# A change to a kernel

A Trainium2 kernel in Tile for eight cores. Each change is traced through the code before it is run; then its result is given, and at the end why.

## The reference

~~~python
import numpy as np
import jax
import jax.numpy as jnp
def _softmax(x, axis=-1):
    return jax.nn.softmax(x, axis=axis)
def _gelu(x):
    return jax.nn.gelu(x, approximate=True)
def _silu(x):
    return jax.nn.silu(x)
def _sigmoid(x):
    return jax.nn.sigmoid(x)
def _layernorm(x, axis=-1, eps=1e-05):
    m = jnp.mean(x, axis=axis, keepdims=True)
    v = jnp.var(x, axis=axis, keepdims=True)
    return (x - m) / jnp.sqrt(v + eps)
def _scatter_add(tgt, idx, src, axis=0):
    return tgt.at[idx].add(src)
def _segment_sum(src, seg, n):
    return jax.ops.segment_sum(src, seg, n)
kernel_name = 'mk_adaln_d1_jaxref_r8_3d26af'
def setup_float32(seed: int=0):
    np.random.seed(seed)
    _w = jnp.asarray
    def _L0_attn_setup():
        import jax, jax.numpy as jnp
        import numpy as np
        NORM_EPS = 1e-06
        QK_SCALE = 1.0 / 128.0
        ROTARY_BASE = 1250
        INFTY_APPROX = 1e+30
        B, T, M, H, D = (2, 256, 128, 8, 128)
        def _rmsnorm(x, eps=NORM_EPS):
            ms = jnp.mean(jnp.square(x), axis=-1, keepdims=True)
            return x / jnp.sqrt(ms + eps)
        def _rope(x, base=ROTARY_BASE):
            length, width = (x.shape[-2], x.shape[-1])
            half = width // 2
            pos = jnp.arange(length, dtype=x.dtype)[:, None]
            freqs = jnp.power(jnp.asarray(base, x.dtype), -jnp.arange(half, dtype=x.dtype) / half)[None, :]
            rad = pos * freqs
            cos = jnp.cos(rad)[None, None]
            sin = jnp.sin(rad)[None, None]
            even, odd = jnp.split(x, 2, axis=-1)
            return jnp.concatenate([even * cos - odd * sin, even * sin + odd * cos], axis=-1)
        key = jax.random.key(0)
        ks = jax.random.split(key, 5)
        std = M ** (-0.5)
        return {'x': jax.random.normal(ks[0], (B, T, M), jnp.float32), 'wq': jax.random.normal(ks[1], (M, H, D), jnp.float32) * std, 'wk': jax.random.normal(ks[2], (M, H, D), jnp.float32) * std, 'wv': jax.random.normal(ks[3], (M, H, D), jnp.float32) * std, 'wo': jax.random.normal(ks[4], (H, D, M), jnp.float32) * std}
    _L0_attn_in = _L0_attn_setup()
    def _L0_ffn_setup():
        import jax, jax.numpy as jnp
        import numpy as np
        B, T, C = (2, 256, 128)
        E = 8
        K = 2
        DFF = 4 * C
        key = jax.random.key(0)
        ks = jax.random.split(key, 7)
        s_in = 1.0 / np.sqrt(C)
        s_ff = 1.0 / np.sqrt(DFF)
        return {'inputs': jax.random.normal(ks[0], (B, T, C), dtype=jnp.float32), 'Wr': jax.random.uniform(ks[1], (C, E), jnp.float32, -s_in, s_in), 'br': jax.random.uniform(ks[2], (E,), jnp.float32, -s_in, s_in), 'W1': jax.random.uniform(ks[3], (E, C, DFF), jnp.float32, -s_in, s_in), 'b1': jax.random.uniform(ks[4], (E, DFF), jnp.float32, -s_in, s_in), 'W2': jax.random.uniform(ks[5], (E, DFF, C), jnp.float32, -s_ff, s_ff), 'b2': jax.random.uniform(ks[6], (E, C), jnp.float32, -s_ff, s_ff)}
    _L0_ffn_in = _L0_ffn_setup()
    _L0_c = _w((lambda *s: np.random.randn(*s).astype(np.float32) * 0.05)(32, 128))
    _L0_wmod = _w((lambda *s: np.random.randn(*s).astype(np.float32) * 0.05)(128, 6 * 128) * 128 ** (-0.5))
    _d = {'L0_attn_x': _L0_attn_in['x'], 'L0_attn_wq': _L0_attn_in['wq'], 'L0_attn_wk': _L0_attn_in['wk'], 'L0_attn_wv': _L0_attn_in['wv'], 'L0_attn_wo': _L0_attn_in['wo'], 'L0_ffn_Wr': _L0_ffn_in['Wr'], 'L0_ffn_br': _L0_ffn_in['br'], 'L0_ffn_W1': _L0_ffn_in['W1'], 'L0_ffn_b1': _L0_ffn_in['b1'], 'L0_ffn_W2': _L0_ffn_in['W2'], 'L0_ffn_b2': _L0_ffn_in['b2'], 'L0_c': _L0_c, 'L0_wmod': _L0_wmod}
    _x0 = _d['L0_attn_x']
    _d['L0_attn_x'] = jax.random.normal(jax.random.fold_in(jax.random.key(0), 1), (32, 256, 128), dtype=_x0.dtype)
    del _x0
    return _d
def reference_float32(L0_attn_x, L0_attn_wq, L0_attn_wk, L0_attn_wv, L0_attn_wo, L0_ffn_Wr, L0_ffn_br, L0_ffn_W1, L0_ffn_b1, L0_ffn_W2, L0_ffn_b2, L0_c, L0_wmod):
    def _L0_attn_ref(x, wq, wk, wv, wo):
        import jax, jax.numpy as jnp
        import numpy as np
        NORM_EPS = 1e-06
        QK_SCALE = 1.0 / 128.0
        ROTARY_BASE = 1250
        INFTY_APPROX = 1e+30
        B, T, M, H, D = (2, 256, 128, 8, 128)
        def _rmsnorm(x, eps=NORM_EPS):
            ms = jnp.mean(jnp.square(x), axis=-1, keepdims=True)
            return x / jnp.sqrt(ms + eps)
        def _rope(x, base=ROTARY_BASE):
            length, width = (x.shape[-2], x.shape[-1])
            half = width // 2
            pos = jnp.arange(length, dtype=x.dtype)[:, None]
            freqs = jnp.power(jnp.asarray(base, x.dtype), -jnp.arange(half, dtype=x.dtype) / half)[None, :]
            rad = pos * freqs
            cos = jnp.cos(rad)[None, None]
            sin = jnp.sin(rad)[None, None]
            even, odd = jnp.split(x, 2, axis=-1)
            return jnp.concatenate([even * cos - odd * sin, even * sin + odd * cos], axis=-1)
        q = jnp.einsum('bim,mhd->bhid', x, wq)
        k = jnp.einsum('bim,mhd->bhid', x, wk)
        v = jnp.einsum('bim,mhd->bhid', x, wv)
        q = _rmsnorm(q)
        k = _rmsnorm(k)
        q = _rope(q)
        k = _rope(k)
        mult = jnp.asarray(QK_SCALE ** 0.5, q.dtype)
        s = jnp.einsum('bhid,bhjd->bhij', q * mult, k * mult)
        t = s.shape[-1]
        mask = (jnp.arange(t)[:, None] < jnp.arange(t)[None, :]).astype(s.dtype)
        s = s - jnp.asarray(INFTY_APPROX, s.dtype) * mask[None, None]
        p = jax.nn.softmax(s, axis=-1)
        o = jnp.einsum('bhij,bhjd->bhid', p, v)
        return jnp.einsum('bhid,hdm->bim', o, wo)
    def _L0_ffn_ref(inputs, Wr, br, W1, b1, W2, b2):
        import jax, jax.numpy as jnp
        import numpy as np
        B, T, C = (2, 256, 128)
        E = 8
        K = 2
        DFF = 4 * C
        scores = jax.nn.softmax(inputs @ Wr + br, axis=-1)
        _, top_idx = jax.lax.top_k(scores, K)
        mask = jax.nn.one_hot(top_idx, E, dtype=scores.dtype).sum(-2)
        masked = jnp.where(mask > 0, scores, -jnp.inf)
        weights = jax.nn.softmax(masked, axis=-1)
        hid = jax.nn.gelu(jnp.einsum('btc,ecd->bted', inputs, W1) + b1, approximate=False)
        expert_out = jnp.einsum('bted,edc->btec', hid, W2) + b2
        expert_out = jnp.where(jnp.isnan(expert_out), 0.0, expert_out)
        return jnp.einsum('bte,btec->btc', weights, expert_out)
    x = L0_attn_x
    mod = (_silu(L0_c) @ L0_wmod).reshape(L0_c.shape[0], 6, 1, -1)
    sa, ca, ga, sb, cb, gb = (mod[:, 0], mod[:, 1], mod[:, 2], mod[:, 3], mod[:, 4], mod[:, 5])
    ga = (2 * (ga >= 0) - 1) * jnp.maximum(jnp.abs(ga), 0.25)
    gb = (2 * (gb >= 0) - 1) * jnp.maximum(jnp.abs(gb), 0.25)
    h = _layernorm(x, axis=-1) * (1 + ca) + sa
    x = x + ga * _L0_attn_ref(h, L0_attn_wq, L0_attn_wk, L0_attn_wv, L0_attn_wo)
    h = _layernorm(x, axis=-1) * (1 + cb) + sb
    x = x + gb * _L0_ffn_ref(h, L0_ffn_Wr, L0_ffn_br, L0_ffn_W1, L0_ffn_b1, L0_ffn_W2, L0_ffn_b2)
    return x
_drawn_inputs = setup_float32
def setup_float32(seed=0):
    import zlib
    import numpy as np
    out = dict(_drawn_inputs(seed))
    spreads = {}
    factors = {'L0_attn_wq': 5.968,
     'L0_attn_wk': 5.999,
     'L0_ffn_br': 5.926,
     'L0_ffn_b1': 8.0,
     'L0_ffn_b2': 8.0}
    for name, (base, spread) in spreads.items():
        noise = np.random.default_rng([zlib.crc32(name.encode()), seed]).standard_normal(out[name].shape)
        drawn = base * np.exp(spread * noise) if base else spread * noise
        out[name] = jnp.asarray(drawn.astype(out[name].dtype))
    for name, factor in factors.items():
        out[name] = (out[name] * factor).astype(out[name].dtype)
    return out
def setup_inputs():
    return {k: jnp.asarray(v).astype(jnp.bfloat16) for k, v in setup_float32(0).items()}
def reference(**inputs):
    out = reference_float32(**{k: v.astype(jnp.float32) for k, v in inputs.items()})
    return jax.tree.map(lambda v: v.astype(jnp.bfloat16), out)
~~~

## The kernel

This version passes the check below. Lines that stand in the diff are not repeated here, as marked.

~~~python
import numpy as np
import ml_dtypes
import concourse.bass as bass
from concourse import mybir
BF = mybir.dt.bfloat16
F32 = mybir.dt.float32
ACT = mybir.ActivationFunctionType
ALU = mybir.AluOpType
AX = mybir.AxisListType
NB = 4
H = 8
EPS_LN = 1e-5
EPS_QK = 128 * 1e-6
SQ_POOL = 2
RM_POOL = 2
def input_shard_spec():
    ax = ("core_a", "core_b", "hbm")
    return {"L0_attn_x": (ax, None, None), "L0_c": (ax, None)}
def P8(h):
    return 512 * (h % 2) + 128 * (h // 2)
def P4(h):
    return 512 * (h % 2) + 256 * (h // 2 % 2)
def _consts():
    pos = np.arange(256, dtype=np.float64)[None, :]
    freq = 1250.0 ** (-np.arange(64, dtype=np.float64) / 64)[:, None]
    rad = pos * freq
    cos = np.tile(np.cos(rad), (2, 1))
    sin = np.tile(np.sin(rad), (2, 1))
    ident = np.eye(128)
    i = np.arange(128)
    neg = np.where(i[None, :] > i[:, None], -1e30, 0.0)
    half = np.zeros((128, 2))
    half[:64, 0] = 1
    half[64:, 1] = 1
    ones = np.ones((128, 128))
    big = np.concatenate([cos, sin, ident, neg, ones, half], axis=1)
    sel = np.zeros((8, 8, 128))
    for h in range(8):
        sel[h, h, :] = 1
    sel16 = np.zeros((16, 8, 128))
    for k in range(8):
        for a in range(2):
            sel16[2 * k + a, k, 64 * a : 64 * a + 64] = 1
    both = np.zeros((16, 2048))
    both[:8, :1024] = sel.reshape(8, 1024)
    both[:, 1024:] = sel16.reshape(16, 1024)
    return big.astype(ml_dtypes.bfloat16), both.astype(ml_dtypes.bfloat16)
def kernel(tc, ins, outs):
    nc = tc.nc
    x_d, c_d = ins["L0_attn_x"], ins["L0_c"]
    out_d = outs[0]
    big_np, sel_np = _consts()
    big_d = nc.inline_tensor(big_np, name="k_big")
    sel_d = nc.inline_tensor(sel_np, name="k_sel")
    CW = big_np.shape[1]
    from contextlib import ExitStack
    with ExitStack() as es:
# ... lines 58 to 94 stand in the diff
        w2_d = ins["L0_ffn_W2"][:, :, :].rearrange("e (t p) c -> p (e t) c", p=128)
        for g in range(2):
            nc.sync.dma_start(out=w1[:, 4 * g : 4 * g + 4, :], in_=w1_d[:, 4 * g : 4 * g + 4, :])
            nc.sync.dma_start(out=w2[:, 16 * g : 16 * g + 16, :], in_=w2_d[:, 16 * g : 16 * g + 16, :])
        cos = big[:, 0:256]
        sin = big[:, 256:512]
        ident = big[:, 512:640]
# ... lines 102 to 167 stand in the diff
            i = nc.scalar.activation(*args, **kw)
            phase["insts"].append(i.ins)
            if phase["gate"] is not None:
                tc.add_manual_dep(i.ins, phase["gate"].name, NS, reason="table phase")
            return i
        def table_phase(name):
            g = nc.scalar.preload_act_table_set(name)
            for i in phase["insts"]:
                tc.add_manual_dep(g.ins, i.name, NS, reason="table phase")
            if phase["gate"] is not None:
                tc.add_manual_dep(g.ins, phase["gate"].name, NS, reason="table phase")
            phase["gate"], phase["insts"] = g.ins, []
        def norm_stats(src, n, name):
            st = wp.tile([128, n, 6], F32, name=name + "_st")
            ag = wp.tile([128, n, 2], F32, name=name + "_ag")
            for t in range(n):
                nc.vector.bn_stats(st[:, t, :], src(t))
                nc.vector.bn_aggr(ag[:, t, :], st[:, t, :])
            ln = wp.tile([128, n], F32, name=name + "_ln")
            rs = wp.tile([128, n], F32, name=name + "_rs")
# ... lines 188 to 202 stand in the diff
            xe = wp.tile([128, n], F32, name="nw_x")
            nc.vector.tensor_scalar_add(xe[:], src, EPS_QK)
            hb = wp.tile([128, n], I32, name="nw_h")
            nc.vector.tensor_scalar(hb[:], xe[:].bitcast(I32), 1, None, op0=ALU.logical_shift_right)
            y = wp.tile([128, n], F32, name="nw_y")
            nc.vector.tensor_scalar(y[:].bitcast(I32), hb[:], -1.0, float(0x5F3759DF), op0=ALU.mult, op1=ALU.add)
            t = wp.tile([128, n], F32, name="nw_t")
            for k in range(2):
                nc.vector.tensor_tensor(t[:], y[:], y[:], op=ALU.mult)
                nc.vector.scalar_tensor_tensor(t[:], xe[:], -0.5, t[:], op0=ALU.mult, op1=ALU.mult)
                nc.vector.scalar_tensor_tensor(dst if k == 1 else y[:], t[:], 1.5, y[:], op0=ALU.add, op1=ALU.mult)
        x1 = cp.tile([128, 8, 128], F32, name="x1")
        h2T = cp.tile([128, 4, 256], BF, name="h2T")
        wgt = cp.tile([128, 8, 8], F32, name="wgt")
        wgtT = cp.tile([8, 8, 128], BF, name="wgtT")
# ... lines 218 to 234 stand in the diff
                        )
                    nc.scalar.copy(raw[:, s].rearrange("p e t -> p (e t)"), pq[:])
                if p < SQ_POOL:
# ... lines 238 to 243 stand in the diff
                        for e in range(2):
# ... lines 245 to 384 stand in the diff
            bc = lambda a: a.to_broadcast([128, 2, 8])
            fl = lambda a: a[:].rearrange("p t e -> p (t e)")
            ex = wp.tile([128, 2, 8], F32, name="ex")
            nc.vector.tensor_tensor(ex[:], lg[:], bc(top[:, :, 0:1]), op=ALU.subtract)
# ... lines 389 to 400 stand in the diff
            nc.vector.reciprocal(sm2[:], sm2[:])
            wslc = wgt[:, 2 * b : 2 * b + 2, :]
# ... lines 403 to 445 stand in the diff
            with tc.collective(replica_groups=[list(range(8))], shared_outs=[dst], sems=1) as cc:
                (recv,) = cc.sems
                inc = cc.remote_dma_broadcast_einops(dst, ob[:].rearrange("p t c -> p (t c)"), remote_sem=recv, repeat="R p f -> S p R f")
                cc.wait_inc(recv, inc, acquire=[dst])
# ... lines 450 to 470 stand in the diff
~~~

## The check

Each version is built for the chip and then run in the instruction-level simulator with its race detector on. The run must end, and the outputs must be finite and agree with the reference within bounds. A version can fail by a data race, a semaphore race, a deadlock, NaN or inf, wrong values, a read of memory that it has not written, or a refusal by the build. The simulator fills memory that was never written with NaN and refuses most reads of bytes that still belong to an earlier tile. Tile gives a tile its slot at its first write; tiles of one tag take their slots in the order in which the code first writes them, while other ready work may be reordered; a deadlock over slots is found when the kernel is built. The race detector takes semaphore waits and drains, with what follows from them, as order. Queue order serves between TensorE's matmuls and transposes, except in the row-tile case below; on another engine it does not order a compute instruction's write after an earlier compute instruction's read, whatever the distance. It also counts as data races, when nothing orders them, two engines on one PSUM bank and 32-partition quadrant, reads included; two matmuls from different row tiles of one tiling mode into one bank and quadrant; and two Pool instructions in which different Q7 cores both read or both write the same 16 partitions, the cores being counted from each operand's start partition. A wait on an engine's compute instruction covers its earlier compute instructions. Most reads of SBUF or PSUM bytes last written under another tensor's name are refused, padding included.

## Change 1, to the kernel above

~~~diff
--- before.py
+++ after.py
@@ -58,37 +58,38 @@
         cp = es.enter_context(tc.sbuf_pool(name="const", bufs=1))
         wp = es.enter_context(tc.sbuf_pool(name="work", bufs=2))
         pp = es.enter_context(tc.psum_pool(name="ps", bufs=1))
-        def ps_big(name, dt=F32):
-            return pp.tile([128, 1024 if dt == F32 else 2048], dt, name=name, tag="big", bufs=2)
-        def ps_small(name, dt=F32):
-            return pp.tile([128, 512 if dt == F32 else 1024], dt, name=name, tag="small", bufs=3)
-        x_sb = cp.tile([128, 8, 128], BF, name="x_sb")
-        nc.sync.dma_start(out=x_sb[:], in_=x_d[:, :, :].rearrange("b (t p) c -> p (b t) c", p=128))
+        def ps(tag, name, dt=F32):
+            w = 1024 if tag == "big" else 512
+            return pp.tile([128, w if dt == F32 else 2 * w], dt, name=name, tag=tag, bufs={"big": 2, "sa": 2, "ssq": 1, "sm": 1}[tag])
         c_sb = cp.tile([4, 128], BF, name="c_sb")
-        nc.scalar.dma_start(out=c_sb[:], in_=c_d[:, :])
+        nc.sync.dma_start(out=c_sb[:], in_=c_d[:, :])
         big = cp.tile([128, CW], BF, name="big")
         nc.scalar.dma_start(out=big[:], in_=big_d[:, :])
+        x_sb = cp.tile([128, 8, 128], BF, name="x_sb")
+        xs = x_d[:, :, :].rearrange("b (t p) c -> p (b t) c", p=128)
+        nc.sync.dma_start(out=x_sb[:, 0:4, :], in_=xs[:, 0:4, :])
         wmod = cp.tile([128, 768], BF, name="wmod")
         nc.sync.dma_start(out=wmod[:], in_=ins["L0_wmod"][:, :])
-        wraw = wp.tile([128, 2, 1024], BF, name="wraw", tag="hid")
-        nc.scalar.dma_start(out=wraw[:, 0, :], in_=ins["L0_attn_wq"][:, :, :].rearrange("m h d -> m (h d)"))
-        nc.sync.dma_start(out=wraw[:, 1, :], in_=ins["L0_attn_wk"][:, :, :].rearrange("m h d -> m (h d)"))
+        wraw = wp.tile([128, 2, 1024], BF, name="wraw", tag="hid", bufs=3)
+        nc.sync.dma_start(out=wraw[:, 0, :], in_=ins["L0_attn_wq"][:, :, :].rearrange("m h d -> m (h d)"))
+        nc.scalar.dma_start(out=wraw[:, 1, :], in_=ins["L0_attn_wk"][:, :, :].rearrange("m h d -> m (h d)"))
+        nc.sync.dma_start(out=x_sb[:, 4:8, :], in_=xs[:, 4:8, :])
         wv = cp.tile([128, 1024], BF, name="wv")
-        nc.scalar.dma_start(out=wv[:], in_=ins["L0_attn_wv"][:, :, :].rearrange("m h d -> m (h d)"))
+        nc.sync.dma_start(out=wv[:], in_=ins["L0_attn_wv"][:, :, :].rearrange("m h d -> m (h d)"))
         wo = cp.tile([128, 8, 128], BF, name="wo")
         nc.sync.dma_start(out=wo[:], in_=ins["L0_attn_wo"][:, :, :].rearrange("h d m -> d h m"))
         selb = cp.tile([16, 2048], BF, name="selb")
-        nc.scalar.dma_start(out=selb[:], in_=sel_d[:, :])
+        nc.sync.dma_start(out=selb[:], in_=sel_d[:, :])
         sel = selb[0:8, 0:1024]
         sel16 = selb[:, 1024:2048]
+        b1r = cp.tile([32, 128], BF, name="b1r")
+        nc.sync.dma_start(out=b1r[:], in_=ins["L0_ffn_b1"][:, :].rearrange("e (t p) -> (e t) p", p=128))
         wr = cp.tile([128, 8], BF, name="wr")
-        nc.scalar.dma_start(out=wr[:], in_=ins["L0_ffn_Wr"][:, :])
+        nc.sync.dma_start(out=wr[:], in_=ins["L0_ffn_Wr"][:, :])
         br = cp.tile([1, 8], BF, name="br")
-        nc.scalar.dma_start(out=br[:], in_=ins["L0_ffn_br"][None, :])
-        b1r = cp.tile([32, 128], BF, name="b1r")
-        nc.scalar.dma_start(out=b1r[:], in_=ins["L0_ffn_b1"][:, :].rearrange("e (t p) -> (e t) p", p=128))
+        nc.sync.dma_start(out=br[:], in_=ins["L0_ffn_br"][None, :])
         b2 = cp.tile([8, 128], BF, name="b2")
-        nc.scalar.dma_start(out=b2[:], in_=ins["L0_ffn_b2"][:, :])
+        nc.sync.dma_start(out=b2[:], in_=ins["L0_ffn_b2"][:, :])
         w1 = cp.tile([128, 8, 512], BF, name="w1")
         w2 = cp.tile([128, 32, 128], BF, name="w2")
         w1_d = ins["L0_ffn_W1"][:, :, :].rearrange("e c f -> c e f")
@@ -102,66 +103,79 @@
         neg = big[:, 640:768]
         ones = big[:, 768:896]
         half = big[:, 896:898]
+        eps_ln = cp.tile([128, 1], F32, name="eps_ln")
+        nc.vector.memset(eps_ln[:], EPS_LN)
+        eps_qk = cp.tile([128, 1], F32, name="eps_qk")
+        nc.vector.memset(eps_qk[:], EPS_QK)
         th = cp.tile([4, 128], F32, name="th")
         nc.scalar.activation(th[:], c_sb[:], ACT.Tanh, scale=0.5)
         sil = cp.tile([4, 128], F32, name="sil")
         nc.vector.tensor_scalar(sil[:], th[:], 1.0, 0.5, op0=ALU.add, op1=ALU.mult)
         silb = cp.tile([4, 128], BF, name="silb")
         nc.vector.tensor_tensor(silb[:], sil[:], c_sb[:], op=ALU.mult)
-        psc = ps_small("psc", BF)
+        psc = ps("sm", "psc", BF)
         nc.tensor.transpose(psc[:, 0:4], silb[:], ident[0:4, 0:4])
         sT = cp.tile([128, 4], BF, name="sT")
         nc.vector.tensor_copy(sT[:], psc[:, 0:4])
-        psm = ps_small("psm")
+        psm = ps("sm", "psm")
         for j in range(6):
             nc.tensor.matmul(psm[:, 4 * j : 4 * j + 4], lhsT=wmod[:, 128 * j : 128 * j + 128], rhs=sT[:], start=True, stop=True)
         modT = cp.tile([128, 6, 4], F32, name="modT")
         nc.vector.tensor_copy(modT[:].rearrange("p a b -> p (a b)"), psm[:, 0:24])
         for j in (1, 4):
             nc.vector.tensor_scalar_add(modT[:, j, :], modT[:, j, :], 1.0)
-        gate = cp.tile([128, 2, 4, 128], F32, name="gate")
-        psg = ps_big("psg")
-        for g, j in ((0, 2), (1, 5)):
-            for b in range(4):
-                nc.tensor.matmul(
-                    psg[:, g * 512 + b * 128 : g * 512 + b * 128 + 128],
-                    lhsT=sT[:, b : b + 1].to_broadcast([128, 128]),
-                    rhs=wmod[:, 128 * j : 128 * j + 128],
-                    start=True,
-                    stop=True,
-                )
-        gm = wp.tile([128, 1024], F32, name="gm", tag="pt0")
-        gflat = gate[:].rearrange("p g b c -> p (g b c)")
-        gneg = wp.tile([128, 1024], F32, name="gneg", tag="pt0")
-        nc.vector.tensor_scalar_max(gflat, psg[:], 0.25)
-        nc.vector.tensor_scalar_min(gneg[:], psg[:], -0.25)
-        nc.vector.tensor_scalar(gm[:], psg[:], 0.0, None, op0=ALU.is_ge)
-        nc.vector.tensor_tensor(gflat, gflat, gneg[:], op=ALU.subtract)
-        nc.vector.tensor_tensor(gflat, gflat, gm[:], op=ALU.mult)
-        nc.vector.tensor_tensor(gflat, gflat, gneg[:], op=ALU.add)
         wqk = cp.tile([128, 2, 4, 2, 2, 64], BF, name="wqk")
         for s in range(2):
             src = wraw[:, s, :].rearrange("m (p a e f) -> m e p a f", p=4, a=2, e=2)
             for e in range(2):
                 nc.gpsimd.tensor_copy(wqk[:, s, :, e, :, :], src[:, e])
-        psv = ps_small("psv", BF)
-        for h in range(8):
-            nc.tensor.transpose(psv[:, 128 * h : 128 * h + 128], wv[:, 128 * h : 128 * h + 128], ident)
-        wvT = wp.tile([128, 8, 128], BF, name="wvT", tag="ow")
-        nc.vector.tensor_copy(wvT[:].rearrange("p h m -> p (h m)"), psv[:])
-        psw = ps_big("psw")
-        for h in range(8):
-            nc.tensor.matmul(psw[:, 128 * h : 128 * h + 128], lhsT=wvT[:, h, :], rhs=wo[:, h, :], start=True, stop=True)
         wvo = cp.tile([128, 1024], BF, name="wvo")
-        nc.scalar.copy(wvo[:], psw[:])
-        psb = ps_small("psb", BF)
-        nc.tensor.transpose(psb[:, 0:32], b1r[:], ident[0:32, 0:32])
+        gate = cp.tile([128, 2, 4, 128], F32, name="gate")
         b1T = cp.tile([128, 32], F32, name="b1T")
-        nc.vector.tensor_copy(b1T[:], psb[:, 0:32])
-        eps_ln = cp.tile([128, 1], F32, name="eps_ln")
-        nc.vector.memset(eps_ln[:], EPS_LN)
-        eps_qk = cp.tile([128, 1], F32, name="eps_qk")
-        nc.vector.memset(eps_qk[:], EPS_QK)
+        def setup2():
+            psv = ps("sa", "psv", BF)
+            for h in range(8):
+                nc.tensor.transpose(psv[:, 128 * h : 128 * h + 128], wv[:, 128 * h : 128 * h + 128], ident)
+            wvT = wp.tile([128, 8, 128], BF, name="wvT", tag="ow", bufs=3)
+            nc.vector.tensor_copy(wvT[:].rearrange("p h m -> p (h m)"), psv[:])
+            yield
+            psw = ps("big", "psw")
+            for h in range(8):
+                nc.tensor.matmul(psw[:, 128 * h : 128 * h + 128], lhsT=wvT[:, h, :], rhs=wo[:, h, :], start=True, stop=True)
+            nc.scalar.copy(wvo[:], psw[:])
+            yield
+            g = cp.tile([128, 2, 4], F32, name="g_c")
+            gn = cp.tile([128, 2, 4], F32, name="g_n")
+            gm = cp.tile([128, 2, 4], F32, name="g_m")
+            src = modT[:, 2:6:3, :]
+            nc.vector.tensor_scalar_max(g[:], src, 0.25)
+            nc.vector.tensor_scalar_min(gn[:], src, -0.25)
+            nc.vector.tensor_scalar(gm[:], src, 0.0, None, op0=ALU.is_ge)
+            nc.vector.tensor_tensor(g[:], g[:], gn[:], op=ALU.subtract)
+            nc.vector.tensor_tensor(g[:], g[:], gm[:], op=ALU.mult)
+            nc.vector.tensor_tensor(g[:], g[:], gn[:], op=ALU.add)
+            ghi = cp.tile([128, 2, 4], BF, name="g_hi")
+            nc.vector.tensor_copy(ghi[:], g[:])
+            glo = cp.tile([128, 2, 4], BF, name="g_lo")
+            nc.vector.tensor_tensor(glo[:], g[:], ghi[:], op=ALU.subtract)
+            yield
+            psg = ps("big", "psg")
+            for j in range(2):
+                for b in range(4):
+                    for n, part in enumerate((ghi, glo)):
+                        nc.tensor.matmul(
+                            psg[:, j * 512 + b * 128 : j * 512 + b * 128 + 128],
+                            lhsT=part[:, j, b : b + 1].to_broadcast([128, 128]),
+                            rhs=ident,
+                            start=(n == 0),
+                            stop=(n == 1),
+                        )
+            nc.scalar.copy(gate[:].rearrange("p g b c -> p (g b c)"), psg[:])
+            yield
+            psb = ps("sm", "psb", BF)
+            nc.tensor.transpose(psb[:, 0:32], b1r[:], ident[0:32, 0:32])
+            nc.vector.tensor_copy(b1T[:], psb[:, 0:32])
+            yield
         NS = mybir.DependencyInfo(mybir.DependencyClass.NoSync, mybir.DependencyReason.DATA)
         phase = {"gate": None, "insts": []}
         def act_t(*args, **kw):
@@ -188,15 +202,15 @@
             act_t(ln[:], ag[:, :, 1], ACT.Ln, bias=eps_ln[:])
             act_t(rs[:], ln[:], ACT.Exp, scale=-0.5)
             return ag, rs
-        def norm_T(src, ag, rs, t0, b, jscale, jbias, dst, eng):
-            xn = wp.tile([128, 2, 128], BF, name="xn")
-            for t in range(2):
-                eng.tensor_scalar(xn[:, t, :], src(t), ag[:, t0 + t, 0:1], rs[:, t0 + t : t0 + t + 1], op0=ALU.subtract, op1=ALU.mult)
-            ps = ps_small("psT", BF)
-            for t in range(2):
-                nc.tensor.transpose(ps[:, 128 * t : 128 * t + 128], xn[:, t, :], ident)
+        def norm_T(src, ag, rs, t0, b, jscale, jbias, dst, tag, pt):
+            xn = wp.tile([128, 2, 128], BF, name="xn", tag=tag)
+            for t in range(2):
+                nc.vector.tensor_scalar(xn[:, t, :], src(t), ag[:, t0 + t, 0:1], rs[:, t0 + t : t0 + t + 1], op0=ALU.subtract, op1=ALU.mult)
+            pst = ps(pt, "psT", BF)
+            for t in range(2):
+                nc.tensor.transpose(pst[:, 128 * t : 128 * t + 128], xn[:, t, :], ident)
             nc.vector.tensor_scalar(
-                dst, ps[:, 0:256], modT[:, jscale, b : b + 1], modT[:, jbias, b : b + 1], op0=ALU.mult, op1=ALU.add
+                dst, pst[:, 0:256], modT[:, jscale, b : b + 1], modT[:, jbias, b : b + 1], op0=ALU.mult, op1=ALU.add
             )
         def rsqrt_dve(dst, src, n):
             I32 = mybir.dt.int32
@@ -218,17 +232,17 @@
         table_phase("natural_log_exp_and_others")
         ag1, rs1 = norm_stats(lambda t: x_sb[:, t, :], 8, "ln1")
         S = [dict() for _ in range(4)]
-        def stage_a(b):
+        def stage_a1(b):
             hT = wp.tile([128, 256], BF, name="hT", bufs=4)
-            norm_T(lambda t: x_sb[:, 2 * b + t, :], ag1, rs1, 2 * b, b, 1, 0, hT[:], nc.vector)
-            qk = wp.tile([128, 4, 2, 2, 256], BF, name="qk", bufs=4)
-            raws = []
-            ssq = pp.tile([128, 512], F32, name="ssq", tag="ssq", bufs=1)
+            norm_T(lambda t: x_sb[:, 2 * b + t, :], ag1, rs1, 2 * b, b, 1, 0, hT[:], "xa", "sa")
+            yield
+            ssq = ps("ssq", "ssq")
+            rots = []
             for p in range(4):
-                raw = wp.tile([128, 2, 2, 256], BF, name="raw", bufs=8)
+                raw = wp.tile([128, 2, 2, 256], BF, name="raw", bufs=4)
                 sq = wp.tile([128, 2, 2, 256], BF, name="sq", bufs=3)
                 for s in range(2):
-                    pq = ps_small("pq")
+                    pq = ps("sa", "pq")
                     for e in range(2):
                         nc.tensor.matmul(
                             pq[:, e * 256 : e * 256 + 256], lhsT=wqk[:, s, p, e].rearrange("m a f -> m (a f)"), rhs=hT[:], start=True, stop=True
@@ -238,6 +252,17 @@
                     nc.gpsimd.tensor_tensor(sq[:], raw[:], raw[:], op=ALU.mult)
                 else:
                     nc.scalar.activation(sq[:].rearrange("p s e t -> p (s e t)"), raw[:].rearrange("p s e t -> p (s e t)"), ACT.Square)
+                rv = raw[:].rearrange("p s e t -> p (s e) t")
+                cc = wp.tile([128, 4, 256], BF, name="cc")
+                ss = wp.tile([128, 4, 256], BF, name="ss")
+                nc.vector.tensor_tensor(cc[:], rv, cos.unsqueeze(1).to_broadcast([128, 4, 256]), op=ALU.mult)
+                nc.vector.tensor_tensor(ss[:], rv, sin.unsqueeze(1).to_broadcast([128, 4, 256]), op=ALU.mult)
+                rot = wp.tile([128, 2, 2, 256], BF, name="rot", bufs=8)
+                c4 = cc[:].rearrange("p (s e) t -> p s e t", s=2)
+                s4 = ss[:].rearrange("p (s e) t -> p s e t", s=2)
+                nc.vector.tensor_tensor(rot[:, :, 0, :], c4[:, :, 0, :], s4[:, :, 1, :], op=ALU.subtract)
+                nc.vector.tensor_tensor(rot[:, :, 1, :], c4[:, :, 1, :], s4[:, :, 0, :], op=ALU.add)
+                rots.append(rot)
                 for t in range(2):
                     for s in range(2):
                         col = ((t * 2 + s) * 4 + p) * 2
@@ -245,140 +270,110 @@
                             nc.tensor.matmul(
                                 ssq[:, col : col + 2], lhsT=sq[:, s, e, 128 * t : 128 * t + 128], rhs=half, start=(e == 0), stop=(e == 1)
                             )
-                raws.append(raw)
+                yield
+            S[b].update(hT=hT, ssq=ssq, rots=rots)
+        def stage_a2(b, newton=False):
+            hT, ssq, rots = S[b]["hT"], S[b]["ssq"], S[b]["rots"]
+            qk = wp.tile([128, 4, 2, 2, 256], BF, name="qk", bufs=3)
+            v = wp.tile([128, 2, 8, 128], BF, name="v", bufs=3)
+            S[b].update(qk=qk, v=v)
             r = wp.tile([128, 2, 2, 4, 2], BF, name="r")
             rflat = r[:].rearrange("p t s q a -> p (t s q a)")
-            if b < 2:
+            if newton:
+                rsqrt_dve(rflat, ssq[:, 0:32], 32)
+            else:
                 lnr = wp.tile([128, 32], F32, name="lnr")
                 act_t(lnr[:], ssq[:, 0:32], ACT.Ln, bias=eps_qk[:])
                 act_t(rflat, lnr[:], ACT.Exp, scale=-0.5)
-            else:
-                rsqrt_dve(rflat, ssq[:, 0:32], 32)
-            prt = ps_small("prt", BF)
+            def vpart(t):
+                for g in range(2):
+                    pv = ps("sa", "pv")
+                    nc.tensor.matmul(pv[:], lhsT=hT[:, 128 * t : 128 * t + 128], rhs=wvo[:, 512 * g : 512 * g + 512], start=True, stop=True)
+                    nc.scalar.copy(v[:, t, 4 * g : 4 * g + 4].rearrange("p h m -> p (h m)"), pv[:])
+            vpart(0)
+            yield
+            prt = ps("sa", "prt", BF)
             for t in range(2):
                 nc.tensor.transpose(prt[0:16, 128 * t : 128 * t + 128], r[:, t].rearrange("p s q a -> p (s q a)"), ident)
             rT = wp.tile([16, 256], BF, name="rT")
             nc.vector.tensor_copy(rT[:], prt[0:16, 0:256])
+            vpart(1)
+            yield
             for p in range(4):
-                rv = raws[p][:].rearrange("p s e t -> p (s e) t")
-                cc = wp.tile([128, 4, 256], BF, name="cc", bufs=3)
-                ss = wp.tile([128, 4, 256], BF, name="ss", bufs=3)
-                nc.vector.tensor_tensor(cc[:], rv, cos.unsqueeze(1).to_broadcast([128, 4, 256]), op=ALU.mult)
-                nc.vector.tensor_tensor(ss[:], rv, sin.unsqueeze(1).to_broadcast([128, 4, 256]), op=ALU.mult)
-                rot = wp.tile([128, 2, 2, 256], BF, name="rot", bufs=4)
-                c4 = cc[:].rearrange("p (s e) t -> p s e t", s=2)
-                s4 = ss[:].rearrange("p (s e) t -> p s e t", s=2)
-                nc.vector.tensor_tensor(rot[:, :, 0, :], c4[:, :, 0, :], s4[:, :, 1, :], op=ALU.subtract)
-                nc.vector.tensor_tensor(rot[:, :, 1, :], c4[:, :, 1, :], s4[:, :, 0, :], op=ALU.add)
-                prb = ps_small("prb")
+                prb = ps("sa", "prb")
                 for s in range(2):
                     k = s * 4 + p
                     nc.tensor.matmul(prb[:, 256 * s : 256 * s + 256], lhsT=sel16[:, 128 * k : 128 * k + 128], rhs=rT[:], start=True, stop=True)
                 rb = wp.tile([128, 2, 256], BF, name="rb", bufs=4)
                 nc.scalar.copy(rb[:].rearrange("p s t -> p (s t)"), prb[:])
                 eng = nc.gpsimd if p < RM_POOL else nc.vector
-                eng.tensor_tensor(qk[:, p], rot[:], rb[:].unsqueeze(2).to_broadcast([128, 2, 2, 256]), op=ALU.mult)
-            v = wp.tile([128, 2, 8, 128], BF, name="v", bufs=4)
-            for t in range(2):
-                pv = ps_big("pv")
-                for g in range(2):
-                    nc.tensor.matmul(
-                        pv[:, 512 * g : 512 * g + 512], lhsT=hT[:, 128 * t : 128 * t + 128], rhs=wvo[:, 512 * g : 512 * g + 512], start=True, stop=True
-                    )
-                nc.scalar.copy(v[:, t].rearrange("p h m -> p (h m)"), pv[:])
-            S[b].update(qk=qk, v=v)
+                eng.tensor_tensor(qk[:, p], rots[p][:], rb[:].unsqueeze(2).to_broadcast([128, 2, 2, 256]), op=ALU.mult)
+                yield
         def qs(b, h, e, lo, hi):
             a = 64 * (h % 2)
             return S[b]["qk"][a : a + 64, h // 2, 0, e, lo:hi]
         def ks(b, h, e, lo, hi):
             a = 64 * (h % 2)
             return S[b]["qk"][a : a + 64, h // 2, 1, e, lo:hi]
-        def stage_m(b):
-            mx = wp.tile([128, 2, 8], BF, name="mx")
-            u = ps_big("u0")
-            for g in range(2):
-                nc.tensor.matmul(u[:, 512 * g : 512 * g + 512], lhsT=ident, rhs=neg.unsqueeze(1).to_broadcast([128, 4, 128]), start=True, stop=False, skip_group_check=True)
-            for e in range(2):
-                for h in range(8):
-                    nc.tensor.matmul(u[:, P8(h) : P8(h) + 128], lhsT=qs(b, h, e, 0, 128), rhs=ks(b, h, e, 0, 128), start=False, stop=(e == 1), skip_group_check=True)
-            nc.vector.tensor_reduce(mx[:, 0, :].rearrange("p (k a) -> p a k", a=2), u[:].rearrange("p (a k j) -> p a k j", a=2, k=4), axis=AX.X, op=ALU.max, negate=True)
+        def stage_x(b):
+            v = S[b]["v"]
+            pt0 = wp.tile([128, 8, 256], BF, name="pt0")
+            pt1 = wp.tile([128, 8, 128], BF, name="pt1")
             for q in range(2):
-                u = ps_big("u1")
-                for g in range(2):
-                    nc.tensor.matmul(
-                        u[:, 512 * g : 512 * g + 512].rearrange("p (h j) -> p h j", h=2)[:, :, 128:256],
-                        lhsT=ident,
-                        rhs=neg.unsqueeze(1).to_broadcast([128, 2, 128]),
-                        start=True,
-                        stop=False,
-                        skip_group_check=True,
-                    )
+                u = ps("big", "w0")
                 for e in range(2):
                     for i in range(4):
                         h = 4 * q + i
-                        nc.tensor.matmul(u[:, P4(h) : P4(h) + 256], lhsT=qs(b, h, e, 128, 256), rhs=ks(b, h, e, 0, 256), start=False, stop=(e == 1), skip_group_check=True)
-                nc.vector.tensor_reduce(mx[:, 1, 4 * q : 4 * q + 4].rearrange("p (k a) -> p a k", a=2), u[:].rearrange("p (a k j) -> p a k j", a=2, k=2), axis=AX.X, op=ALU.max, negate=True)
-            pm = ps_small("pm", BF)
-            for t in range(2):
-                nc.tensor.transpose(pm[0:8, 128 * t : 128 * t + 128], mx[:, t, :], ident)
-            mT = wp.tile([8, 256], BF, name="mT", bufs=4)
-            nc.vector.tensor_copy(mT[:], pm[0:8, 0:256])
-            S[b]["mT"] = mT
-        def stage_x(b):
-            mT, v = S[b]["mT"], S[b]["v"]
-            pt0 = wp.tile([128, 8, 256], BF, name="pt0")
-            pt1 = wp.tile([128, 8, 128], BF, name="pt1")
-            for q in range(2):
-                u = ps_big("w0")
-                for i in range(4):
-                    h = 4 * q + i
-                    nc.tensor.matmul(u[:, P4(h) : P4(h) + 256], lhsT=sel[:, 128 * h : 128 * h + 128], rhs=mT[:], start=(i < 2), stop=False, skip_group_check=True)
-                for e in range(2):
-                    for i in range(4):
-                        h = 4 * q + i
-                        nc.tensor.matmul(u[:, P4(h) : P4(h) + 256], lhsT=ks(b, h, e, 0, 128), rhs=qs(b, h, e, 0, 256), start=False, stop=(e == 1), skip_group_check=True)
+                        nc.tensor.matmul(u[:, P4(h) : P4(h) + 256], lhsT=ks(b, h, e, 0, 128), rhs=qs(b, h, e, 0, 256), start=(e == 0 and i < 2), stop=(e == 1), skip_group_check=True)
                 act_t(pt0[:, 4 * q : 4 * q + 4, :].rearrange("p (k a) j -> p a k j", a=2), u[:].rearrange("p (a k j) -> p a k j", a=2, k=2), ACT.Exp)
                 nc.gpsimd.affine_select(
                     out=pt0[:, 4 * q : 4 * q + 4, 0:128], in_=pt0[:, 4 * q : 4 * q + 4, 0:128], compare_op=ALU.is_ge, fill=0.0, base=0, pattern=[[0, 4], [1, 128]], channel_multiplier=-1
                 )
-            u = ps_big("w1")
-            for h in range(8):
-                nc.tensor.matmul(u[:, P8(h) : P8(h) + 128], lhsT=sel[:, 128 * h : 128 * h + 128], rhs=mT[:, 128:256], start=(h < 2), stop=False, skip_group_check=True)
+                yield
+            u = ps("big", "w1")
             for e in range(2):
                 for h in range(8):
-                    nc.tensor.matmul(u[:, P8(h) : P8(h) + 128], lhsT=ks(b, h, e, 128, 256), rhs=qs(b, h, e, 128, 256), start=False, stop=(e == 1), skip_group_check=True)
+                    nc.tensor.matmul(u[:, P8(h) : P8(h) + 128], lhsT=ks(b, h, e, 128, 256), rhs=qs(b, h, e, 128, 256), start=(e == 0 and h < 2), stop=(e == 1), skip_group_check=True)
             act_t(pt1[:].rearrange("p (k a) j -> p a k j", a=2), u[:].rearrange("p (a k j) -> p a k j", a=2, k=4), ACT.Exp)
             nc.gpsimd.affine_select(out=pt1[:], in_=pt1[:], compare_op=ALU.is_ge, fill=0.0, base=0, pattern=[[0, 8], [1, 128]], channel_multiplier=-1)
+            yield
+            ows = []
             for t in range(2):
                 js = [(pt0[:, :, 128 * t : 128 * t + 128], 0)] + ([(pt1[:], 1)] if t else [])
-                pl = ps_small("pl")
-                po = ps_big("po")
+                pl = ps("sm", "pl")
+                po = ps("big", "po")
+                for h in range(8):
+                    for n, (pt, jt) in enumerate(js):
+                        nc.tensor.matmul(pl[:, h : h + 1], lhsT=pt[:, h, :], rhs=ones[:, 0:1], start=(n == 0), stop=(n == len(js) - 1))
                 for h in range(8):
                     for n, (pt, jt) in enumerate(js):
                         nc.tensor.matmul(po[:, 128 * h : 128 * h + 128], lhsT=pt[:, h, :], rhs=v[:, jt, h, :], start=(n == 0), stop=(n == len(js) - 1))
-                for h in range(8):
-                    for n, (pt, jt) in enumerate(js):
-                        nc.tensor.matmul(pl[:, h : h + 1], lhsT=pt[:, h, :], rhs=ones[:, 0:1], start=(n == 0), stop=(n == len(js) - 1))
                 rl = wp.tile([128, 8], F32, name="rl")
                 nc.vector.reciprocal(rl[:], pl[:, 0:8])
-                ow = wp.tile([128, 8, 128], BF, name="ow")
+                ow = wp.tile([128, 8, 128], BF, name="ow", bufs=3)
                 nc.vector.tensor_tensor(ow[:], po[:].rearrange("p (h m) -> p h m", h=8), rl[:].unsqueeze(2).to_broadcast([128, 8, 128]), op=ALU.mult)
-                pa = ps_small("pa")
+                ows.append(ow)
+                yield
+            pa = ps("sm", "pa")
+            for t in range(2):
                 for h in range(8):
-                    nc.tensor.matmul(pa[:, 0:128], lhsT=ident, rhs=ow[:, h, :], start=(h == 0), stop=(h == 7))
-                tmp = wp.tile([128, 128], F32, name="atmp")
-                nc.vector.tensor_tensor(tmp[:], pa[:, 0:128], gate[:, 0, b, :], op=ALU.mult)
-                nc.vector.tensor_tensor(x1[:, 2 * b + t, :], tmp[:], x_sb[:, 2 * b + t, :], op=ALU.add)
-        def stage_z(b):
+                    nc.tensor.matmul(pa[:, 128 * t : 128 * t + 128], lhsT=ident, rhs=ows[t][:, h, :], start=(h == 0), stop=(h == 7))
+            tmp = wp.tile([128, 2, 128], F32, name="atmp")
+            nc.vector.tensor_tensor(tmp[:], pa[:, 0:256].rearrange("p (t c) -> p t c", t=2), gate[:, 0, b, :].unsqueeze(1).to_broadcast([128, 2, 128]), op=ALU.mult)
+            nc.vector.tensor_tensor(x1[:, 2 * b : 2 * b + 2, :], tmp[:], x_sb[:, 2 * b : 2 * b + 2, :], op=ALU.add)
+            yield
             src = lambda t: x1[:, 2 * b + t, :]
             ag, rs = norm_stats(src, 2, "ln2")
-            norm_T(src, ag, rs, 0, b, 4, 3, h2T[:, b, :], nc.vector)
-            plg = ps_small("plg")
+            yield
+            norm_T(src, ag, rs, 0, b, 4, 3, h2T[:, b, :], "xz", "sm")
+            yield
+            plg = ps("sm", "plg")
             for t in range(2):
                 nc.tensor.matmul(plg[:, 8 * t : 8 * t + 8], lhsT=h2T[:, b, 128 * t : 128 * t + 128], rhs=wr[:], start=True, stop=False)
                 nc.tensor.matmul(plg[:, 8 * t : 8 * t + 8], lhsT=ones[0:1, :], rhs=br[:], start=False, stop=True)
             lg = wp.tile([128, 2, 8], F32, name="lg")
             nc.vector.tensor_copy(lg[:].rearrange("p t e -> p (t e)"), plg[:, 0:16])
+            yield
             top = wp.tile([128, 2, 8], F32, name="top")
             for t in range(2):
                 nc.vector.max(top[:, t, :], lg[:, t, :])
@@ -389,12 +384,14 @@
             act_t(fl(ex), fl(ex), ACT.Exp)
             mk = wp.tile([128, 2, 8], F32, name="mk")
             nc.vector.tensor_tensor(mk[:], lg[:], bc(top[:, :, 1:2]), op=ALU.is_ge)
+            yield
             sm = wp.tile([128, 2, 1], F32, name="sm")
             nc.vector.tensor_reduce(sm[:].rearrange("p t o -> p (t o)"), ex[:], axis=AX.X, op=ALU.add)
             nc.vector.reciprocal(sm[:], sm[:])
             ex2 = wp.tile([128, 2, 8], F32, name="ex2")
             nc.vector.scalar_tensor_tensor(ex2[:], ex[:], -1.0, bc(sm[:]), op0=ALU.add, op1=ALU.mult)
             act_t(fl(ex2), fl(ex2), ACT.Exp)
+            yield
             nc.vector.tensor_tensor(ex2[:], ex2[:], mk[:], op=ALU.mult)
             sm2 = wp.tile([128, 2, 1], F32, name="sm2")
             nc.vector.tensor_reduce(sm2[:].rearrange("p t o -> p (t o)"), ex2[:], axis=AX.X, op=ALU.add)
@@ -403,43 +400,54 @@
             nc.vector.tensor_tensor(wslc, ex2[:], bc(sm2[:]), op=ALU.mult)
             wb = wp.tile([128, 2, 8], BF, name="wb")
             nc.vector.tensor_copy(wb[:], wslc)
-            pw = ps_small("pw", BF)
+            yield
+            pw = ps("sm", "pw", BF)
             for t in range(2):
                 nc.tensor.transpose(pw[0:8, 128 * t : 128 * t + 128], wb[:, t, :], ident)
             nc.vector.tensor_copy(wgtT[:, 2 * b : 2 * b + 2, :].rearrange("p t k -> p (t k)"), pw[0:8, 0:256])
+            yield
         def ffn(g):
             b0 = 2 * g
-            yw = wp.tile([128, 4, 8, 128], BF, name="yw", bufs=1)
-            for e in range(8):
-                hid = wp.tile([128, 4, 512], BF, name="hid")
-                for f in range(4):
-                    ph = ps_small("ph")
-                    nc.tensor.matmul(
-                        ph[:], lhsT=w1[:, e, 128 * f : 128 * f + 128], rhs=h2T[:, b0 : b0 + 2, :].rearrange("p b t -> p (b t)"), start=True, stop=True
+            pf = ps("ssq", "pf")
+            rhs = h2T[:, b0 : b0 + 2, :].rearrange("p b t -> p (b t)")
+            for k in range(4):
+                nc.tensor.matmul(pf[:, 128 * k : 128 * k + 128], lhsT=wgtT[:, 4 * g + k, :], rhs=b2[:], start=True, stop=False, skip_group_check=True)
+            prev = None
+            for e in range(9):
+                if e < 8:
+                    hid = wp.tile([128, 4, 512], BF, name="hid", bufs=3)
+                    for f2 in range(2):
+                        ph = ps("big", "ph")
+                        for i in range(2):
+                            f = 2 * f2 + i
+                            nc.tensor.matmul(ph[:, 512 * i : 512 * i + 512], lhsT=w1[:, e, 128 * f : 128 * f + 128], rhs=rhs, start=True, stop=True)
+                            act_t(hid[:, f, :], ph[:, 512 * i : 512 * i + 512], ACT.Gelu, bias=b1T[:, 4 * e + f : 4 * e + f + 1])
+                        if f2 == 0:
+                            yield
+                if prev is not None:
+                    pe, ph_ = prev
+                    py = ps("sa", "py")
+                    for t in range(4):
+                        for f in range(4):
+                            nc.tensor.matmul(py[:, 128 * t : 128 * t + 128], lhsT=ph_[:, f, 128 * t : 128 * t + 128], rhs=w2[:, 4 * pe + f, :], start=(f == 0), stop=(f == 3))
+                    yw = wp.tile([128, 4, 128], BF, name="yw", bufs=3)
+                    nc.vector.tensor_tensor(
+                        yw[:],
+                        py[:].rearrange("p (t c) -> p t c", t=4),
+                        wgt[:, 4 * g : 4 * g + 4, pe : pe + 1].to_broadcast([128, 4, 128]),
+                        op=ALU.mult,
                     )
-                    act_t(hid[:, f, :], ph[:], ACT.Gelu, bias=b1T[:, 4 * e + f : 4 * e + f + 1])
-                py = ps_small("py")
-                for t in range(4):
-                    for f in range(4):
-                        nc.tensor.matmul(py[:, 128 * t : 128 * t + 128], lhsT=hid[:, f, 128 * t : 128 * t + 128], rhs=w2[:, 4 * e + f, :], start=(f == 0), stop=(f == 3))
-                nc.vector.tensor_tensor(
-                    yw[:, :, e, :],
-                    py[:].rearrange("p (t c) -> p t c", t=4),
-                    wgt[:, 4 * g : 4 * g + 4, e : e + 1].to_broadcast([128, 4, 128]),
-                    op=ALU.mult,
-                )
+                    for k in range(4):
+                        nc.tensor.matmul(pf[:, 128 * k : 128 * k + 128], lhsT=ident, rhs=yw[:, k, :], start=False, stop=(pe == 7), skip_group_check=True)
+                prev = (e, hid)
+                yield
             for b in range(2):
                 ob = wp.tile([128, 2, 128], BF, name="ob")
-                for t in range(2):
-                    k = 2 * b + t
-                    pf = ps_small("pf")
-                    for e in range(8):
-                        nc.tensor.matmul(pf[:, 0:128], lhsT=ident, rhs=yw[:, k, e, :], start=(e == 0), stop=False)
-                    nc.tensor.matmul(pf[:, 0:128], lhsT=wgtT[:, 4 * g + k, :], rhs=b2[:], start=False, stop=True)
-                    tmp = wp.tile([128, 128], F32, name="ftmp")
-                    nc.vector.tensor_tensor(tmp[:], pf[:, 0:128], gate[:, 1, b0 + b, :], op=ALU.mult)
-                    nc.vector.tensor_tensor(ob[:, t, :], tmp[:], x1[:, 4 * g + k, :], op=ALU.add)
+                tmp = wp.tile([128, 2, 128], F32, name="ftmp")
+                nc.vector.tensor_tensor(tmp[:], pf[:, 256 * b : 256 * b + 256].rearrange("p (t c) -> p t c", t=2), gate[:, 1, b0 + b, :].unsqueeze(1).to_broadcast([128, 2, 128]), op=ALU.mult)
+                nc.vector.tensor_tensor(ob[:], tmp[:], x1[:, 2 * b0 + 2 * b : 2 * b0 + 2 * b + 2, :], op=ALU.add)
                 send(b0 + b, ob)
+                yield
         every = cp.tile([128, 4, 8, 256], BF, name="every")
         def send(b, ob):
             dst = every[:, b]
@@ -450,21 +458,40 @@
             od = out_d[:, :, :].rearrange("(r b) (t p) c -> b t p r c", r=8, p=128)
             for t in range(2):
                 nc.sync.dma_start(out=od[b, t], in_=every[:, b, :, 128 * t : 128 * t + 128])
-        stage_a(0)
-        stage_a(1)
-        for b in (0, 1):
-            stage_m(b)
-            stage_x(b)
-            stage_z(b)
-        stage_a(2)
-        stage_a(3)
-        stage_m(2)
-        stage_m(3)
+        def merge(*gens):
+            st = [[g, n, 0] for g, n in gens]
+            while st:
+                st.sort(key=lambda r: r[2] / r[1])
+                try:
+                    next(st[0][0])
+                    st[0][2] += 1
+                except StopIteration:
+                    st.pop(0)
+                else:
+                    continue
+        def chain(*gens):
+            for g in gens:
+                yield from g
+        def inter(*gens):
+            st = [[g, n, 0] for g, n in gens]
+            while st:
+                st.sort(key=lambda r: r[2] / r[1])
+                try:
+                    next(st[0][0])
+                except StopIteration:
+                    st.pop(0)
+                    continue
+                st[0][2] += 1
+                yield
+        merge((stage_a1(0), 5), (setup2(), 5))
+        merge((stage_a2(0), 6), (stage_a1(1), 5))
+        merge((stage_x(0), 14), (inter((stage_a2(1), 6), (stage_a1(2), 5)), 11))
+        merge((stage_x(1), 14), (inter((stage_a2(2), 6), (stage_a1(3), 5)), 11))
         table_phase("gelu_and_others")
-        ffn(0)
+        a23 = stage_a2(3, newton=True)
+        next(a23)
+        merge((ffn(0), 20), (a23, 7))
         table_phase("natural_log_exp_and_others")
-        for b in (2, 3):
-            stage_x(b)
-            stage_z(b)
+        merge((stage_x(2), 14), (stage_x(3), 14))
         table_phase("gelu_and_others")
-        ffn(1)
+        merge((ffn(1), 20))
~~~

### Trace

1. The diff, hunk by hunk.
 - Lines 58–94: the PSUM helper becomes `ps(tag, ...)` with tags big (2 slots of 2 banks), sa (2), ssq (1) and sm (1). DMAs change queue, `x_sb` loads in two halves, `hid` has 3 slots.
 - Lines 102–167: `gate` is built from `modT` through a hi/lo split; `setup2` is a generator.
 - Lines 188–234: `norm_T` takes an SBUF tag and a PSUM tag; `stage_a1` starts.
 - Lines 238–384: rope moves before the norm scale; `rot` has 8 slots, `qk` and `v` 3. `stage_m` (row maxima) is gone; `stage_x` masks after Exp, holds two `ow` tiles, and absorbs `stage_z`.
 - Lines 389–445: yields; `ffn` accumulates all experts and the b2 term in one bank `pf`.
 - Lines 450–470: merges set the trace order.

2. PSUM total. big 2×2, sa 2, ssq 1 and sm 1 make 8 banks, exactly the bank count the Trainium skill gives. A BF16 `sa` tile is 1024 × 2 = 2 KiB, one bank. `wraw` and `hid` are both 4096 bytes per partition, so the shared tag keeps its size. SBUF drops with `raw` 8 to 4 and the old 8-expert `yw` gone.

3. Can Exp overflow without the maximum? `rsqrt` of the sum of squares plus `EPS_QK` scales q and k to norm at most 1, so the score lies in about [-1, 1]. Exp stays within about 0.37 to 2.72. Keys later than queries are zeroed by `affine_select` with value j − p ≥ 0. Row sums include the diagonal, so `reciprocal` sees a positive value. Finite and equivalent.

4. Score bits: `start=(e == 0 and i < 2)`. For q=0, h=0 starts bank 0 at column 0; h=1 starts bank 1 at column 512. h=2 writes column 256 of bank 0 with no start, finds clear bits and overwrites. e=1 adds. The w1 form with P8 behaves alike for h=0..7. Even h uses rows 0–63 and bank 0; odd h uses rows 64–127 and bank 1, so the two row tiles never share a bank.

5. Does the one `ssq` slot deadlock? `merge((stage_a2(0), 6), (stage_a1(1), 5))` sorts stably, so `stage_a2(0)` runs first, and its first segment reads `ssq[:, 0:32]` before `stage_a1(1)` writes a new one. `inter` lists a2 first as well. `next(a23)` reads ssq of b=3 before `ffn(0)` writes `pf`. Every sm, sa and big tile ends its use before the next yield. Closed.

6. The longer-lived SBUF tiles. `rot`: 4 for b and 4 for b+1 make 8. `qk` and `v` of b=3 replace those of b=0, whose `stage_x(0)` is complete. `hid`: e and e−1 live, 3 slots.
 `ow` in `merge((stage_x(2), 14), (stage_x(3), 14))`: the stable sort alternates as 2,3,3,2,2,3,3,2. Segment 4 gives ow(3,0), ow(2,0); segment 5 gives ow(2,1), then ow(3,1), a fourth with `bufs=3`. Does it lock? `pa` of b=3 comes first in sm; its t=0 loop reads only ow(3,0), and needs the sm slot that `nc.vector.reciprocal(rl[:], pl[:, 0:8])` frees without ow(3,1). After those eight matmuls ow(3,0) is free, ow(3,1) is written and t=1 proceeds. No cycle, as other ready work may move ahead.

7. New gate. `modT[:, 2:6:3, :]` selects 2 and 5, the old pair. lhsT is a column broadcast to 128 and rhs is `ident`, so every output row holds g[c]. hi starts and lo adds at once, before the next block's start, so the group is complete when its bits are cleared. `ghi` plus `glo` keeps about 16 bits. Closed.

8. Other groups sharing a bank. `ssq`, `py`, `pl` and `plg` each finish one column block before the next starts; `pa` finishes t=0 before t=1. Clearing the bits of a finished block leaves its data, so these hold.

9. `pf` in `ffn`. It is one bank of 512 fp32 columns. The lines are:
 `for k in range(4): nc.tensor.matmul(pf[:, 128 * k : 128 * k + 128], lhsT=wgtT[...], rhs=b2[:], start=True, stop=False, skip_group_check=True)`.
 The later adds are `lhsT=ident, rhs=yw[:, k, :], start=False, stop=(pe == 7)`.
 Are the four blocks still open when another start reaches the bank? Yes: stop is False and the expert adds follow. The Trainium skill's PSUM page states that a start matmul clears written bits over the whole 2 KiB bank on the quadrants written, and that an earlier group's next non-start matmul then overwrites.
 By hand: k=0 writes columns 0–127 and sets their bits. k=1 start clears all 512 columns and sets 128–255. k=2 clears again and sets 256–383. k=3 clears again and leaves only 384–511 set.
 First expert, pe=0: k=0, 1, 2 find clear bits, so `yw` replaces the weighted b2 term. k=3 finds set bits and adds. pe=1 to pe=7 add everywhere.
 The result is that blocks 0, 1 and 2 lack `wgtT @ b2`, while block 3 has it. `skip_group_check=True` turns off the group check that could object, and no error is raised.

10. Size of the loss. b2 is uniform within ±1/√512 ≈ 0.044, times 8, so ±0.354, rms near 0.2. Two routed experts with weights near one half give about 0.14. The gate has magnitude at least 0.25 and, with small modulation, sits near that, so about 0.035 rms goes missing on three quarters of the rows, peaks near 0.09. Outputs are of order 1 and bf16 rounding is an order of magnitude lower. It occurs in both `ffn(0)` and `ffn(1)`, on every schedule.

11. Remaining places. `ffn` reads `wgtT`, `wgt` and `h2T` of b0 and b0+1 after their `stage_x` has ended. The final `tmp` slices `pf` by 256 per b, matching k = 2b + t. `setup2` writes `wvo`, `gate` and `b1T` before any traced reader. `act_t` phases keep trace order, and `a23` uses the Newton path, so no Ln or Exp falls into the gelu phase.

12. Weighing. Slots, banks and row tiles close. The certain fault is the repeated `start=True` in `pf`: finite results with the second-layer bias missing from three of four token blocks. The only doubt is whether the bounds admit an error of about 3 percent. The forecast is wrong values.

Verdict before the run: it gives wrong values (chance of passing: 10 in 100).

### Result

The version gave wrong values.

~~~text
AssertionError: relative error 3.198529e-02 > 2e-2
assert 0.031985286204054254 < 0.02
~~~

## Trying a fix

Step 9 of the trace found this fault: the loop over `k` in `ffn` passes `start=True` four times into the one bank of `pf`. The message's relative error, 3.198529e-02 against the bound 2e-2, fits step 10's estimate of about 3 percent. The repair must start that bank once, at `k == 0`.

~~~diff
--- before.py
+++ after.py
@@ -412,5 +412,5 @@
             rhs = h2T[:, b0 : b0 + 2, :].rearrange("p b t -> p (b t)")
             for k in range(4):
-                nc.tensor.matmul(pf[:, 128 * k : 128 * k + 128], lhsT=wgtT[:, 4 * g + k, :], rhs=b2[:], start=True, stop=False, skip_group_check=True)
+                nc.tensor.matmul(pf[:, 128 * k : 128 * k + 128], lhsT=wgtT[:, 4 * g + k, :], rhs=b2[:], start=(k == 0), stop=False, skip_group_check=True)
             prev = None
             for e in range(9):
~~~

The start at k=0 clears the whole bank. The blocks k=1 to 3 then find clear bits, overwrite and set their own, so all expert adds accumulate onto the b2 term. All writes cover 128 partitions and stay in TensorE program order. No slot or byte is added. The remaining risk is a second numerical error below the missing bias, such as the unmaximised Exp or the hi/lo gate; both look small. Chance of passing: 90 in 100.

The patched version passed the check.

The pass confirms that a single start in `pf` brings the output within the bound; the patched version was not run on a chip. The patch cures the fault: all four blocks now keep their bias term. It gives up no overlap and no part of the change. The pass does not measure how much error remains below the bound, and no hunk was tested alone. The figure of about 3 percent, which the try credits to step 10, stands in step 12; step 10 gives about 0.035 rms on three quarters of the rows, against outputs of order 1.

## Why change 1 failed

The deciding rule is on the Trainium skill's PSUM page: a start matmul clears the written bits over the whole 2 KiB bank on the quadrants it writes, but keeps the data. The page gives this as measured on trn2, so a chip would give wrong numbers too.

The first kernel gave every `k` its own `pf` tile, with the start on expert 0 and the bias last, so no other group's start fell inside its accumulation.

The trace in hindsight. Step 9 decided the case, and the result and the one-line repair bear it out.

Step 6 holds on recount: `stage_x` writes its first `ow` in segment 4, and the order 2,3,3,2,2,3,3,2 puts `stage_x(3)` first in even segments, which gives ow(3,0), ow(2,0). The patched version shows that the slot, bank and `ow` orders of steps 5 and 6 build and run.

Step 12 left open only whether the bounds admit the error. They did not, and its forecast of wrong values was right.

To carry over. When separate PSUM accumulators are merged into column blocks of one bank, list every start matmul while any block is still open: each clears the written bits of the whole bank on its quadrants, so among blocks that are open together on the same quadrants only the first matmul may carry it. Blocks that each finish before the next one starts may each keep their own start.
